# A change to a kernel

A Trainium2 kernel in Tile. Each change is traced through the code before it is run; then its result is given, and at the end why.

## The inputs

From the reference program:

~~~python
kernel_name = 'mk_seq_preln_d2_jaxref_r8_1abd85'
~~~

The reference program's inputs, by name, type and shape:

~~~text
L0_attn_z: float32 [2, 1024, 128]
L0_attn_wq: float32 [128, 64]
L0_attn_wk: float32 [128, 64]
L0_attn_wv: float32 [128, 64]
L0_attn_fcq_w: float32 [64, 1024]
L0_attn_fcq_b: float32 [1024]
L0_attn_fck_w: float32 [64, 1024]
L0_attn_fck_b: float32 [1024]
L0_attn_fcv_w: float32 [64, 1024]
L0_attn_fcv_b: float32 [1024]
L0_attn_fco_w: float32 [1024, 128]
L0_attn_fco_b: float32 [128]
L0_ffn_router_w: float32 [8, 128]
L0_ffn_up_proj: float32 [8, 128, 256]
L0_ffn_down_proj: float32 [8, 128, 128]
L1_attn_W_kv_down: float32 [128, 128]
L1_attn_W_k_up: float32 [128, 128]
L1_attn_W_v_up: float32 [128, 128]
L1_attn_W_q: float32 [128, 128]
L1_attn_W_q_rope: float32 [128, 32]
L1_attn_W_k_rope: float32 [128, 32]
L1_attn_W_o: float32 [128, 128]
L1_ffn_Wr1: float32 [128, 32]
L1_ffn_br1: float32 [32]
L1_ffn_Wr2: float32 [32, 8]
L1_ffn_br2: float32 [8]
L1_ffn_Ws1: float32 [128, 512]
L1_ffn_bs1: float32 [512]
L1_ffn_Ws2: float32 [512, 128]
L1_ffn_bs2: float32 [128]
L1_ffn_We1: float32 [8, 128, 512]
L1_ffn_be1: float32 [8, 512]
L1_ffn_We2: float32 [8, 512, 128]
L1_ffn_be2: float32 [8, 128]
~~~

## The kernel

This version passes the check below. Parts that the changes do not touch are left out, as marked.

~~~python
import math
from contextlib import ExitStack
import concourse.bass as bass
import concourse.tile as tile
from concourse import mybir
# ... lines 6 to 11 stand in the diff
ET = mybir.EngineType
P = 128
C = 128
NB = 2
T = 1024
NT = T // P
QB = 512
NQB = T // QB
TPB = QB // P
H0, D0 = 16, 64
# ... lines 22 to 27 stand in the diff
    return ap.to_broadcast(list(shape))
@with_exitstack
def two_layers(ctx, tc, a, out):
    nc = tc.nc
    const = ctx.enter_context(tc.tile_pool(name="const", bufs=1))
    psum = {}
    def enter_psum(stack, ns, nt, na):
        for k, bufs in (("s", ns), ("t", nt), ("a", na)):
            psum[k] = stack.enter_context(tc.tile_pool(name=f"ps{k}", bufs=bufs, space=bass.MemoryType.PSUM))
    small = ctx.enter_context(tc.tile_pool(name="small", bufs=4))
    def wide():
        return psum["s"].tile([P, 2 * QB], F32, tag="s", name="ps_s")
    def bank():
        return psum["t"].tile([P, QB], F32, tag="t", name="ps_t")
    def acc_bank():
# ... lines 43 to 49 stand in the diff
        xb = const.tile([P, NT, C], F32, tag=f"x{b}", name=f"x{b}")
        src = a["x"][b].rearrange("(t p) c -> p t c", p=P)
        for n in range(NQB):
            nc.sync.dma_start(out=xb[:, n * TPB:(n + 1) * TPB, :], in_=src[:, n * TPB:(n + 1) * TPB, :])
        xs.append(xb)
    ident = const.tile([P, P], F32, tag="ident", name="ident")
    make_identity(nc, ident)
    ones_row = const.tile([1, P], F32, tag="ones_row", name="ones_row")
# ... lines 58 to 66 stand in the diff
        for t in range(NT):
            nc.vector.bn_stats(stats[:, t, :], xb[:, t, :])
            nc.vector.bn_aggr(mv[:, t, :], stats[:, t, :])
            if t % 2 == 1:
                yield
        std = small.tile([P, NT], F32, tag="std", name="std", bufs=2)
# ... lines 73 to 79 stand in the diff
                yield
# ... lines 81 to 87 stand in the diff
            nc.scalar.copy(lnT[:, n * 2 * P:(n + 1) * 2 * P], ps[:, :2 * P])
    def layernorm_T(b, pool):
        got = []
# ... lines 91 to 109 stand in the diff
        def pick(values, tag):
            m, r = t2(f"r_m{tag}"), t2(f"r_k{tag}")
            eq, hot = t3("r_eq"), t3(f"r_h{tag}")
            nc.vector.tensor_reduce(m[:, :, 0], values, AX.X, ALU.max)
            nc.vector.tensor_tensor(eq, values, bc(m, shape), ALU.is_equal)
            nc.vector.tensor_tensor(eq, eq, rank3, ALU.mult)
            nc.vector.tensor_reduce(r[:, :, 0], eq, AX.X, ALU.max)
# ... lines 117 to 125 stand in the diff
            nc.scalar.activation(g2, den, AF.Exp, scale=0.5)
            nc.vector.tensor_scalar(den, g2, 1.0, None, ALU.add)
            nc.vector.reciprocal(g1, den)
            nc.vector.tensor_tensor(g2, g2, g1, ALU.mult)
        else:
            nc.vector.tensor_tensor(den, m1, m2, ALU.add)
# ... lines 132 to 137 stand in the diff
        gT = pool.tile([NE, T], F32, tag="gT", name="gT", bufs=2)
        for n in range(NQB):
            ps = bank()
            for q in range(TPB):
# ... lines 142 to 147 stand in the diff
            nc.tensor.transpose(ps[:, q * P:(q + 1) * P], oT[:, q * P:(q + 1) * P], ident)
        xv = xs[b][:, n * TPB:(n + 1) * TPB, :].rearrange("p t c -> p (t c)")
        nc.vector.tensor_tensor(xv, ps, xv, ALU.add)
    def run_skewed(steps, skew):
        waiting = []
        for first, second in steps:
            got = first()
            waiting.append((second, got))
            if len(waiting) > skew:
                f, g = waiting.pop(0)
                f(g)
        for f, g in waiting:
            f(g)
    with ExitStack() as st:
        enter_psum(st, 2, 3, 1)
        w0 = st.enter_context(tc.tile_pool(name="w0", bufs=1))
        a0 = st.enter_context(tc.tile_pool(name="a0", bufs=1))
        dr = st.enter_context(tc.tile_pool(name="dr0", bufs=2, space=bass.MemoryType.DRAM))
        NP = H0 // 2
        wqk = load(w0, "wqk", [C, 2 * D0], a["wqk"], nc.scalar)
        wv = load(w0, "wv", [C, D0], a["wv"], nc.scalar)
        fcqk = w0.tile([P, H0 * D0], F32, tag="fcqk", name="fcqk")
        for h, k in enumerate(("fcq", "fck")):
            nc.scalar.dma_start(out=fcqk[h * D0:(h + 1) * D0, :], in_=a[k][:D0, :])
        fcv = load(w0, "fcv", [D0, H0 * D0], a["fcv"][:D0, :], nc.scalar)
        bias = {}
        for k in "qkv":
            bias[k] = load(w0, f"b{k}", [P, NP], a[f"fc{k}"][D0:D0 + 1, :].rearrange("o (j p) -> p (o j)", p=P),
# ... lines 176 to 185 stand in the diff
            lnT = got[0]
            zqk = a0.tile([P, T], F32, tag="zqk", name="zqk", bufs=2)
            zv = a0.tile([P, NT, D0], F32, tag="zv", name="zv", bufs=2)
            lat[b] = zqk, zv
            for n in range(NQB):
                yield
                cols = slice(n * QB, (n + 1) * QB)
                ps = bank()
                nc.tensor.matmul(ps, wqk, lnT[:, cols], start=True, stop=True)
                nc.vector.tensor_copy(zqk[:, cols], ps)
            yield
            ps = bank()
            for t in range(NT):
                nc.tensor.matmul(ps[:, t * D0:(t + 1) * D0], lnT[:, t * P:(t + 1) * P], wv, start=True, stop=True)
            nc.scalar.copy(zv.rearrange("p t d -> p (t d)"), ps)
        def output_weights():
            fcvT = w0.tile([P, NP, D0], F32, tag="fcvT", name="fcvT")
            ps = bank()
            for j in range(NP):
                nc.tensor.transpose(ps[:, j * D0:(j + 1) * D0], fcv[:, j * P:(j + 1) * P], ident[:D0, :D0])
            nc.vector.tensor_copy(fcvT.rearrange("p j d -> p (j d)"), ps)
            for n in range(2):
                yield
                ps = bank()
                for q in range(NP // 2):
                    j = n * NP // 2 + q
                    for h in range(2):
                        rows = slice(h * D0, (h + 1) * D0)
# ... lines 214 to 216 left out
        def output_bias():
# ... lines 218 to 221 left out
            row = w0.tile([1, C], F32, tag="obrow", name="obrow")
# ... lines 223 to 229 left out
        def project_qk(b, pr, n):
# ... lines 231 to 234 left out
            z, cols = lat[b][0], slice(n * QB, (n + 1) * QB)
            got = []
            for h in range(2):
                ps = bank()
                rows = slice(h * D0, (h + 1) * D0)
# ... lines 240 to 245 left out
        N = len(units)
        probs, probsT, sums, recips, accs, aoTs = {}, {}, {}, {}, {}, {}
        def scores(i):
            b, pr, qt = units[i]
            qk = pairs[b, pr]
            s = [wide(), wide()]
            for n in range(2):
                for h in range(2):
                    rows = slice(h * D0, (h + 1) * D0)
# ... lines 255 to 261 left out
        def exponentials(i, s, nmx):
            b, pr, qt = units[i]
# ... lines 264 to 275 left out
        def scale(key, rs):
# ... lines 277 to 279 left out
            rows = small.tile([2 * NT, P], F32, tag="rsT0", name="rsT0", bufs=2)
            nc.scalar.copy(rows, ps[:2 * NT, :P])
            r = a0.tile([P, T], F32, tag="recip", name="recip", bufs=2)
            flat = dr.tile([2, T], F32, tag="flat", name="flat")
# ... lines 284 to 298 left out
        def values(i):
            b, pr, qt = units[i]
# ... lines 301 to 303 left out
            acc, zv = accs[key], lat[b][1]
            cols = slice(qt % TPB * P, (qt % TPB + 1) * P)
# ... lines 306 to 315 left out
        def project_out(b, t0, nt, js):
# ... lines 317 to 322 left out
            xv = xs[b][:, t0:t0 + nt, :].rearrange("p t c -> p (t c)")
            nc.vector.tensor_tensor(xv, ps[:, :nt * C], xv, ALU.add)
        with tc.manual_schedule(engines={ET.PE, ET.DVE, ET.Activation}):
# ... lines 326 to 332 left out
            for i in range(N + 3):
# ... lines 334 to 359 left out
                b, pr, qt = units[i]
# ... lines 361 to 378 left out
    w1 = ctx.enter_context(tc.tile_pool(name="w1", bufs=1))
    wkv = load(w1, "wkv", [C, C], a["w_kv_down"], nc.sync)
    wqk1 = {}
    for k in "qk":
        w = w1.tile([C, 3, 2, 64], F32, tag=f"w{k}1", name=f"w{k}1")
        for g in range(2):
            src = a[f"w{k}1"][g]
            nc.sync.dma_start(out=w[:, g, :, :32], in_=src[:, :64].rearrange("c (o d) -> c o d", o=2))
            for o in range(2):
                nc.sync.dma_start(out=w[:, g, o, 32:], in_=src[:, 64:96])
                nc.sync.dma_start(out=w[:, 2, o, g * 32:(g + 1) * 32], in_=src[:, 96:128])
        wqk1[k] = w
    wv1 = load(w1, "wv1", [C, H1 * D1], a["w_v_up"], nc.sync)
    wo1 = load(w1, "wo1", [H1 * D1, C], a["w_o"], nc.sync)
    cosT = w1.tile([P, T], F32, tag="cosT", name="cosT")
    sinT = w1.tile([P, T], F32, tag="sinT", name="sinT")
    hmask = w1.tile([P, 4], F32, tag="hmask", name="hmask")
    for o in range(2):
        rows, rot = slice(o * 64, o * 64 + 32), slice(o * 64 + 32, o * 64 + 64)
        nc.gpsimd.memset(cosT[rows, :], 1.0)
        nc.gpsimd.memset(sinT[rows, :], 0.0)
        nc.sync.dma_start(out=cosT[rot, :], in_=a["c_rope"][:32, :])
        nc.sync.dma_start(out=sinT[rot, :], in_=a["c_rope"][32:, :])
        nc.sync.dma_start(out=hmask[rows, :], in_=a["c_hmask"][:32, :4])
        nc.gpsimd.memset(hmask[rot, :], 1.0)
# ... lines 404 to 420 stand in the diff
            rps = bank()
            for t in range(NT):
                nc.tensor.matmul(rps[:, t * NE:(t + 1) * NE], lnT[:, t * P:(t + 1) * P], router0,
                                 start=True, stop=True)
            gT = top2(rps[:, :NT * NE].rearrange("p (t e) -> p t e", e=NE), f0, False)
            for n in range(NQB):
                cols = slice(n * QB, (n + 1) * QB)
                acc = acc_bank()
                def first(e):
                    s, gb = wide(), bank()
                    for i in range(2):
                        nc.tensor.matmul(s[:, i * QB:(i + 1) * QB], up0[:, e, i * P:(i + 1) * P],
                                         lnT[:, cols], start=True, stop=True)
                    nc.tensor.matmul(gb, sel[:, e, :], gT[:, cols], start=True, stop=True)
                    h = f0.tile([P, QB], F32, tag="h", name="h", bufs=4)
                    nc.scalar.activation(h, s[:, :QB], AF.Silu)
                    nc.vector.tensor_tensor(h, h, s[:, QB:], ALU.mult)
                    nc.vector.tensor_tensor(h, h, gb, ALU.mult)
                    return h
                def second(h, e):
                    nc.tensor.matmul(acc, down0[:, e, :], h, start=(e == 0), stop=(e == NE - 1))
                run_skewed([(lambda e=e: first(e), lambda h, e=e: second(h, e)) for e in range(NE)], 1)
                oT = f0.tile([C, QB], F32, tag="oT", name="oT", bufs=2)
                nc.scalar.copy(oT, acc)
                add_transposed(b, n, oT)
# ... lines 446 to 457 stand in the diff
            lnT = got[0]
            ckv = a1.tile([C, T], F32, tag="ckv", name="ckv")
            for n in range(NQB):
                yield
                cols = slice(n * QB, (n + 1) * QB)
                ps = bank()
# ... lines 464 to 471 stand in the diff
                for n in range(NQB):
                    yield
                    cols = slice(n * QB, (n + 1) * QB)
                    rot = a1.tile([P, QB], F32, tag="rot", name="rot", bufs=2)
                    for m, dst, table in ((2, rot, sinT), (0, o[0][:, cols], cosT), (1, o[1][:, cols], cosT)):
                        ps = bank()
                        nc.tensor.matmul(ps, w[:, m, :], src[:, cols], start=True, stop=True)
# ... lines 479 to 495 stand in the diff
        def short(i):
            return i < N and units[i][1] < TPB
        def scores(i):
            b, qt, pr = units[i]
            nk = (qt + 1) * P
            if short(i):
                both = wide()
                s = [both[:, h * QB:(h + 1) * QB] for h in range(2)]
            else:
                s = [wide(), wide()]
            for n in range((nk + QB - 1) // QB):
# ... lines 507 to 514 stand in the diff
            nmx = small.tile([P, 1], F32, tag="nmx", name="nmx", bufs=4)
            nc.vector.tensor_tensor_reduce(s[:, :nk], s[:, :nk], cmask[:, T - nk:], -1.0, 3e38,
                                           ALU.add, ALU.min, nmx)
            return nmx
        def exponentials(i, s, nmx):
            b, qt, pr = units[i]
            nk = (qt + 1) * P
            if pr == 0:
                sums[b, qt] = small.tile([P, H1], F32, tag="ssum1", name="ssum1", bufs=2)
            p = a1.tile([P, 2, T], F32, tag="p", name="p", bufs=2)
            probs[i] = p
            for h in range(2):
                head = pr // 4 * 8 + h * 4 + pr % 4
                nc.scalar.activation(p[:, h, :nk], s[h][:, :nk], AF.Exp, bias=nmx[h], scale=-1.0,
                                     accum_out=sums[b, qt][:, head:head + 1])
        def blocks(i):
            return [(h, j) for h in range(2) for j in range(units[i][1] + 1)]
        def fill(i, f):
            ps = bank()
            for c, (h, j) in enumerate(blocks(i)[4 * f:4 * f + 4]):
                nc.tensor.transpose(ps[:, c * P:(c + 1) * P], probs[i][:, h, j * P:(j + 1) * P], ident)
            return ps
        def evict(i, f, ps, copy):
            n = min(4, len(blocks(i)) - 4 * f)
            copy(probsT[i][:, 4 * f:4 * f + n, :], ps[:, :n * P].rearrange("p (j q) -> p j q", q=P))
        def reciprocals(key):
            rs = small.tile([P, H1], F32, tag="rs1", name="rs1", bufs=2)
            nc.vector.reciprocal(rs, sums.pop(key))
            full = small.tile([P, H1, D1], F32, tag="rsw1", name="rsw1", bufs=2)
            nc.vector.tensor_copy(full, bc(rs.unsqueeze(2), [P, H1, D1]))
            return full
        def spread(key, full):
            ps = bank()
            nc.tensor.matmul(ps[:, :P], full.rearrange("p h d -> p (h d)"), ident, start=True, stop=True)
            r = small.tile([P, P], F32, tag="recip1", name="recip1", bufs=2)
            nc.scalar.copy(r, ps[:, :P])
            recips[key] = r
        def values(i):
            b, qt, pr = units[i]
            if pr == 0:
                accs[b, qt] = acc_bank()
            acc = accs[b, qt]
# ... lines 557 to 563 stand in the diff
            if pr == 7:
                aoT = small.tile([H1 * D1, P], F32, tag="ao1", name="ao1", bufs=2)
                nc.vector.tensor_tensor(aoT, acc[:, :P], recips.pop((b, qt)), ALU.mult)
                outs[b, qt] = aoT
        def project_out(b, qt):
            ps = bank()
            nc.tensor.matmul(ps[:, :C], outs.pop((b, qt)), wo1, start=True, stop=True)
# ... lines 571 to 582 stand in the diff
                issued[i] = s, [maximum(i, s[0]), maximum(i, s[1])]
            for i in range(N + 3):
                ends = units[i - 1][:2] if 1 <= i <= N and units[i - 1][2] == 7 else None
                ahead = short(i) and short(i + 1)
                if i < N and i not in issued:
                    if ahead:
                        issue(i)
                    else:
                        s = scores(i)
                if ahead:
                    issue(i + 1)
                ps = []
                if 1 <= i <= N:
                    nf = (len(blocks(i - 1)) + 3) // 4
                    probsT[i - 1] = a1.tile([P, 2 * NT, P], F32, tag="pT", name="pT", bufs=2)
                    for f in range(nf):
                        ps.append(fill(i - 1, f))
                        if f == 0 and not short(i - 1):
                            evict(i - 1, 0, ps[0], nc.scalar.copy)
                if i < N:
# ... lines 603 to 608 left out
                if ps:
                    del probs[i - 1]
                    if short(i - 1):
                        turn = nf == 1 and i % 2 == 0
                        evict(i - 1, 0, ps[0], nc.scalar.copy if turn else nc.vector.tensor_copy)
                        if nf > 1:
                            evict(i - 1, 1, ps[1], nc.scalar.copy)
                    else:
                        for f in range(1, nf):
                            evict(i - 1, f, ps[f], nc.scalar.copy if f == 3 else nc.vector.tensor_copy)
                if 2 <= i <= N + 1:
                    values(i - 2)
                    if units[i - 2] == (0, NT - 1, 7):
                        spread_values(1)
                if ends:
# ... lines 624 to 693 stand in the diff
        return np.asarray(v).reshape(1, -1)
    def rotary(w):
        w = np.asarray(w)
        return [w, w[:, DR // 2:], w[:, :DR // 2]]
    def heads_and_rotary(w, r):
        w = np.asarray(w)
        return np.stack([np.concatenate([w[:, g * 64:(g + 1) * 64], *rotary(r)], 1) for g in range(2)])
    a0 = {k: np.asarray(i[f"L0_attn_{k}"]) for k in
          ("z", "wq", "wk", "wv", "fcq_w", "fcq_b", "fck_w", "fck_b", "fcv_w", "fcv_b", "fco_w", "fco_b")}
    f1 = {k: np.asarray(i[f"L1_ffn_{k}"]) for k in
          ("Wr1", "br1", "Wr2", "br2", "Ws1", "bs1", "Ws2", "bs2", "We1", "be1", "We2", "be2")}
    a = {
        "x": a0["z"], "wqk": np.concatenate([a0["wq"], a0["wk"]], 1), "wv": a0["wv"],
        "fco_w": a0["fco_w"], "fco_b": row(a0["fco_b"]),
        "router_w": np.asarray(i["L0_ffn_router_w"]).T,
        "up_proj": i["L0_ffn_up_proj"], "down_proj": i["L0_ffn_down_proj"],
# ... lines 710 to 712 left out
        "wr1": f1["Wr1"], "br1": f1["br1"].reshape(-1, 1),
# ... lines 714 to 725 left out
    hmask = np.zeros((64 + DR, 8), f)
# ... lines 727 to 745 left out
~~~

## The check

Each version is built for the chip and then run in the instruction-level simulator with its race detector on. The run must end, and the outputs must be finite and agree with the reference within bounds. A version can fail by a data race, a semaphore race, a deadlock, NaN or inf, wrong values, a read of memory that it has not written, or a refusal by the build. The simulator fills memory that was never written with NaN and refuses most reads of bytes that still belong to an earlier tile. Tile gives a tile its slot at its first write; tiles of one tag take their slots in the order in which the code first writes them, while other ready work may be reordered; a deadlock over slots is found when the kernel is built.

## Change 1, to the kernel above

~~~diff
--- before.py
+++ after.py
@@ -6,6 +6,8 @@
 from concourse._compat import with_exitstack
 from concourse.masks import make_identity
 F32 = mybir.dt.float32
+I32 = mybir.dt.int32
+U32 = mybir.dt.uint32
 AF = mybir.ActivationFunctionType
 ALU = mybir.AluOpType
 AX = mybir.AxisListType
@@ -22,6 +24,7 @@
 H1, D1, DR = 16, 8, 32
 NE = 8
 NI = 4
+NS = (2 * T - NE) // P + NE
 EPS = 1e-5
 NEG = -1e30
 def bc(ap, shape):
@@ -43,7 +46,8 @@
         return psum["a"].tile([P, QB], F32, tag="a", name="ps_a")
     def load(pool, name, shape, src, eng):
         t = pool.tile(list(shape), F32, tag=name, name=name)
-        eng.dma_start(out=t, in_=src)
+        eng.dma_start(out=t if len(src.shape) == 2 else t.rearrange("p (a b) -> p a b", b=src.shape[-1])
+                      if len(shape) == 2 else t, in_=src)
         return t
     xs = []
     for b in range(NB):
@@ -58,9 +62,15 @@
     nc.vector.memset(ones_row, 1.0)
     eps_col = const.tile([P, 1], F32, tag="eps_col", name="eps_col")
     nc.vector.memset(eps_col, EPS)
-    sel = const.tile([NE, NE, P], F32, tag="sel", name="sel")
+    upper = load(const, "upper", [P, P], a["c_causal"], nc.scalar)
+    nc.vector.tensor_scalar(upper, upper, 0.0, None, ALU.is_lt)
+    ones = const.tile([P, P], F32, tag="ones", name="ones")
+    nc.vector.memset(ones, 1.0)
+    late0 = ctx.enter_context(ExitStack())
+    f0w = late0.enter_context(tc.tile_pool(name="f0w", bufs=1, side="right"))
+    sel = f0w.tile([NE, NE, P], F32, tag="sel", name="sel")
     nc.vector.tensor_copy(sel, bc(ident[:NE, :NE].unsqueeze(2), [NE, NE, P]))
-    def layernorm_steps(b, pool, got, bufs=2):
+    def layernorm_steps(b, pool, got, bufs=2, tag="lnT", keep=None):
         xb = xs[b]
         stats = small.tile([P, NT, 6], F32, tag="bnst", name="bnst", bufs=2)
         mv = small.tile([P, NT, 2], F32, tag="bnmv", name="bnmv", bufs=2)
@@ -73,7 +83,7 @@
         nc.scalar.activation(std, mv[:, :, 1], AF.Sqrt, bias=eps_col)
         rstd = small.tile([P, NT], F32, tag="rstd", name="rstd", bufs=2)
         nc.vector.reciprocal(rstd, std)
-        lnT = pool.tile([C, T], F32, tag="lnT", name="lnT", bufs=bufs)
+        lnT = pool.tile([C, T], F32, tag=tag, name=tag, bufs=bufs)
         got.append(lnT)
         for n in range(NT // 2):
             if n:
@@ -81,7 +91,7 @@
             ps = bank()
             for q in range(2):
                 t = n * 2 + q
-                y = small.tile([P, C], F32, tag="lny", name="lny", bufs=3)
+                y = keep[:, t, :] if keep is not None else small.tile([P, C], F32, tag="lny", name="lny", bufs=3)
                 nc.vector.tensor_scalar(y, xb[:, t, :], mv[:, t, 0:1], rstd[:, t:t + 1],
                                         ALU.subtract, ALU.mult)
                 nc.tensor.transpose(ps[:, q * P:(q + 1) * P], y, ident)
@@ -91,19 +101,18 @@
         for _ in layernorm_steps(b, pool, got):
             pass
         return got[0]
-    def top2(logits_ps, pool, softmax_of_top):
+    def picks(lg, softmax_of_top, got):
         shape = [P, NT, NE]
         def t3(tag):
             return small.tile(shape, F32, tag=tag, name=tag, bufs=1)
         def t2(tag):
             return small.tile([P, NT, 1], F32, tag=tag, name=tag, bufs=1)
-        lg = t3("r_lg")
-        nc.vector.tensor_copy(lg, logits_ps)
         mx, ssum, rs = t2("r_mx"), t2("r_sum"), t2("r_rs")
         nc.vector.tensor_reduce(mx[:, :, 0], lg, AX.X, ALU.max)
         nc.vector.tensor_tensor(lg, lg, bc(mx, shape), ALU.subtract)
         pr = t3("r_pr")
         nc.scalar.activation(pr, lg, AF.Exp)
+        yield
         nc.vector.tensor_reduce(ssum[:, :, 0], pr, AX.X, ALU.add)
         nc.vector.reciprocal(rs, ssum)
         nc.vector.tensor_tensor(pr, pr, bc(rs, shape), ALU.mult)
@@ -117,9 +126,11 @@
             nc.vector.tensor_tensor(hot, eq, bc(r, shape), ALU.is_equal)
             return m, hot
         m1, hot1 = pick(pr, "1")
+        yield
         rest = t3("r_rest")
         nc.vector.scalar_tensor_tensor(rest, hot1, -2.0, pr, ALU.mult, ALU.add)
         m2, hot2 = pick(rest, "2")
+        yield
         g1, g2, den = t2("r_g1"), t2("r_g2"), t2("r_den")
         if softmax_of_top:
             nc.vector.tensor_tensor(den, m2, m1, ALU.subtract)
@@ -132,6 +143,15 @@
             nc.vector.reciprocal(den, den)
             nc.vector.tensor_tensor(g1, m1, den, ALU.mult)
             nc.vector.tensor_tensor(g2, m2, den, ALU.mult)
+        got += [hot1, hot2, g1, g2]
+    def top2(logits_ps, pool, softmax_of_top):
+        got = []
+        lg = small.tile([P, NT, NE], F32, tag="r_lg", name="r_lg", bufs=1)
+        nc.vector.tensor_copy(lg, logits_ps)
+        for _ in picks(lg, softmax_of_top, got):
+            pass
+        hot1, hot2, g1, g2 = got
+        shape = [P, NT, NE]
         nc.vector.tensor_tensor(hot1, hot1, bc(g1, shape), ALU.mult)
         nc.vector.tensor_tensor(hot2, hot2, bc(g2, shape), ALU.mult)
         nc.vector.tensor_tensor(hot1, hot1, hot2, ALU.add)
@@ -142,6 +162,49 @@
                 nc.tensor.transpose(ps[:NE, q * P:(q + 1) * P], hot1[:, n * TPB + q, :], ident)
             nc.vector.tensor_copy(gT[:, n * QB:(n + 1) * QB], ps[:NE, :])
         return gT
+    def places(hot1, hot2, got):
+        shape = [P, NT, NE]
+        hot = small.tile(shape, F32, tag="s_hot", name="s_hot", bufs=1)
+        nc.vector.tensor_tensor(hot, hot1, hot2, ALU.add)
+        flat = hot.rearrange("p t e -> p (t e)")
+        n = NT * NE
+        ps = bank()
+        nc.tensor.matmul(ps[:, :n], upper, flat, start=True, stop=False)
+        for d in range(1, NT):
+            nc.tensor.matmul(ps[:, d * NE:n], ones, flat[:, :n - d * NE], start=False, stop=(d == NT - 1))
+        total = bank()
+        nc.tensor.matmul(total[:, :n], ones, flat, start=True, stop=True)
+        yield
+        count = small.tile([P, NE, 1], F32, tag="s_cnt", name="s_cnt", bufs=1)
+        nc.vector.tensor_reduce(count[:, :, 0], total[:, :n].rearrange("p (t e) -> p e t", e=NE), AX.X, ALU.add)
+        pos = small.tile(shape, F32, tag="s_pos", name="s_pos", bufs=1)
+        nc.vector.tensor_copy(pos, ps[:, :n].rearrange("p (t e) -> p t e", e=NE))
+        square = [P, NE, NE]
+        wide_e = small.tile(square, F32, tag="s_sq", name="s_sq", bufs=1)
+        tiles = small.tile([P, NE], F32, tag="s_tl", name="s_tl", bufs=1)
+        upto = small.tile([P, 1, NE], F32, tag="s_up", name="s_up", bufs=1)
+        nc.vector.tensor_tensor(wide_e, bc(count, square), bc(steps128.unsqueeze(1), square), ALU.is_gt)
+        nc.vector.tensor_reduce(tiles, wide_e, AX.X, ALU.add)
+        nc.vector.tensor_tensor(wide_e, bc(tiles.unsqueeze(1), square), before, ALU.mult)
+        nc.vector.tensor_reduce(upto[:, 0, :], wide_e, AX.X, ALU.add)
+        yield
+        base = small.tile([P, 1, NE], F32, tag="s_bs", name="s_bs", bufs=1)
+        nc.vector.tensor_tensor(base[:, 0, :], upto[:, 0, :], tiles, ALU.subtract)
+        nc.vector.scalar_tensor_tensor(pos, bc(base, shape), float(P), pos, ALU.mult, ALU.add)
+        rows = small.tile([P, 2, NT], F32, tag="s_rw", name="s_rw", bufs=1)
+        for k, h in enumerate((hot1, hot2)):
+            nc.vector.tensor_tensor(hot, h, pos, ALU.mult)
+            nc.vector.tensor_reduce(rows[:, k, :], hot, AX.X, ALU.add)
+        row = small.tile([P, 2, NT], U32, tag="s_ru", name="s_ru", bufs=2)
+        nc.vector.tensor_copy(row, rows)
+        yield
+        ge = small.tile([1, NS, NE], F32, tag="s_ge", name="s_ge", bufs=1)
+        ef = small.tile([1, NS], F32, tag="s_ef", name="s_ef", bufs=1)
+        ei = small.tile([1, NS], I32, tag="s_ei", name="s_ei", bufs=2)
+        nc.vector.tensor_tensor(ge, bc(nth.unsqueeze(2), [1, NS, NE]), bc(upto[:1], [1, NS, NE]), ALU.is_ge)
+        nc.vector.tensor_reduce(ef, ge, AX.X, ALU.add)
+        nc.vector.tensor_scalar(ei, ef, float(NE - 1), None, ALU.min)
+        got += [row, ei]
     def add_transposed(b, n, oT):
         ps = bank()
         for q in range(TPB):
@@ -176,10 +239,16 @@
                            nc.sync)
         fco = load(w0, "fco", [P, NP, C], a["fco_w"].rearrange("(j p) c -> p j c", p=P), nc.scalar)
         fco_b = load(w0, "fco_b", [1, C], a["fco_b"], nc.scalar)
+        steps128 = const.tile([P, NE], F32, tag="steps128", name="steps128")
+        before = const.tile([P, NE, NE], F32, tag="before", name="before")
+        nth = const.tile([1, NS], F32, tag="nth", name="nth")
         router0 = load(const, "router0", [C, NE], a["router_w"], nc.gpsimd)
         rank3 = load(const, "rank3", [P, NT, NE], a["c_rank"], nc.gpsimd)
-        up0 = load(const, "up0", [C, NE, 2 * P], a["up_proj"].rearrange("e c d -> c e d"), nc.gpsimd)
-        down0 = load(const, "down0", [P, NE, C], a["down_proj"].rearrange("e d c -> d e c"), nc.gpsimd)
+        nc.vector.tensor_scalar(steps128, rank3[:, 0, :], -float(P), float(P * NE), ALU.mult, ALU.add)
+        nc.vector.tensor_tensor(before, bc(rank3[:, :1, :], [P, NE, NE]), rank3.rearrange("p e r -> p r e"), ALU.is_ge)
+        nc.gpsimd.iota(nth, [[1, NS]], base=0, channel_multiplier=0, allow_small_or_imprecise_dtypes=True)
+        up0 = load(f0w, "up0", [C, NE, 2 * P], a["up_proj"].rearrange("e c d -> c e d"), nc.gpsimd)
+        down0 = load(f0w, "down0", [P, NE, C], a["down_proj"].rearrange("e d c -> d e c"), nc.gpsimd)
         def latents(b):
             got = []
             yield from layernorm_steps(b, a0, got)
@@ -404,17 +473,6 @@
     cmask = w1.tile([P, T], F32, tag="cmask", name="cmask")
     nc.gpsimd.memset(cmask[:, :T - P], 0.0)
     nc.sync.dma_start(out=cmask[:, T - P:], in_=a["c_causal"])
-    wr1 = load(w1, "wr1", [C, 32], a["wr1"], nc.gpsimd)
-    br1 = load(w1, "br1", [32, 1], a["br1"], nc.gpsimd)
-    wr2 = load(w1, "wr2", [33, NE], a["wr2"], nc.gpsimd)
-    bs1 = load(w1, "bs1", [P, NI], a["bs1"], nc.gpsimd)
-    be1 = load(w1, "be1", [P, NE, NI], a["be1"], nc.gpsimd)
-    bs2 = load(w1, "bs2", [C, 1], a["bs2"], nc.gpsimd)
-    be2 = load(w1, "be2", [NE, C], a["be2"], nc.gpsimd)
-    ws1 = load(w1, "ws1", [C, NI * P], a["ws1"], nc.gpsimd)
-    ws2 = load(w1, "ws2", [P, NI, C], a["ws2"].rearrange("(i p) c -> p i c", p=P), nc.gpsimd)
-    we1 = load(w1, "we1", [C, NE, NI * P], a["we1"].rearrange("e c d -> c e d"), nc.gpsimd)
-    we2 = load(w1, "we2", [P, NE * NI, C], a["we2"].rearrange("e (i p) c -> p (e i) c", p=P), nc.gpsimd)
     with tc.tile_pool(name="f0", bufs=1) as f0:
         for b in range(NB):
             lnT = layernorm_T(b, f0)
@@ -446,12 +504,163 @@
     for k in "sta":
         psum.pop(k)
     late.close()
+    late0.close()
+    enter_psum(ctx, 2, 3, 1)
+    w2 = ctx.enter_context(tc.tile_pool(name="w2", bufs=1, side="right"))
+    wr1 = load(w2, "wr1", [C, 32], a["wr1"], nc.gpsimd)
+    br1 = load(w2, "br1", [32, 1], a["br1"], nc.gpsimd)
+    wr2 = load(w2, "wr2", [33, NE], a["wr2"], nc.gpsimd)
+    bs1 = load(w2, "bs1", [P, NI], a["bs1"], nc.gpsimd)
+    be1 = load(w2, "be1", [P, NE * NI], a["be1"].rearrange("p e i -> p (e i)"), nc.gpsimd)
+    be2 = load(w2, "be2", [P, NE * C], bc(a["be2"].rearrange("(o e) c -> o (e c)", o=1), [P, NE * C]), nc.gpsimd)
+    bs2 = load(w2, "bs2", [P, C], bc(a["bs2"].rearrange("c o -> o c"), [P, C]), nc.gpsimd)
+    ws1 = load(w2, "ws1", [C, NI * P], a["ws1"], nc.gpsimd)
+    ws2 = load(w2, "ws2", [P, NI, C], a["ws2"].rearrange("(i p) c -> p i c", p=P), nc.gpsimd)
+    we1 = load(w2, "we1", [C, NE * NI * P], a["we1"].rearrange("e c d -> c e d"), nc.gpsimd)
+    we2 = load(w2, "we2", [P, NE * NI * C], a["we2"].rearrange("e (i p) c -> p (e i) c", p=P), nc.gpsimd)
+    f1 = ctx.enter_context(tc.tile_pool(name="f1", bufs=1, side="right"))
+    dr1 = ctx.enter_context(tc.tile_pool(name="dr1", bufs=1, space=bass.MemoryType.DRAM))
+    slots, results = [], []
+    for b in range(NB):
+        slots.append(dr1.tile([NS * P, C], F32, tag="slots", name="slots", bufs=NB))
+        results.append(dr1.tile([NS * P, C], F32, tag="results", name="results", bufs=NB))
+        flat = slots[b].rearrange("(p r) c -> p (r c)", p=P)
+        for c0 in range(0, NS * C, T - P):
+            w = min(T - P, NS * C - c0)
+            nc.sync.dma_start(out=flat[:, c0:c0 + w], in_=cmask[:, :w])
+    norms, gains, rows_of, tiles_of = {}, {}, {}, {}
+    def route1(b, pool):
+        got = []
+        y = pool.tile([P, NT, C], F32, tag="y", name="y", bufs=1)
+        yield from layernorm_steps(b, pool, got, 1, "lnT1", y)
+        norms[b] = lnT = got[0]
+        nc.gpsimd.tensor_tensor(xs[b], xs[b], bc(bs2.unsqueeze(1), [P, NT, C]), ALU.add)
+        logits = small.tile([P, NT, NE], F32, tag="r_lg", name="r_lg", bufs=1)
+        for n in range(NQB):
+            yield
+            r1 = f1.tile([33, QB], F32, tag="r1", name="r1", bufs=1)
+            nc.gpsimd.memset(r1[32:33, :], 1.0)
+            cols = slice(n * QB, (n + 1) * QB)
+            ps = bank()
+            nc.tensor.matmul(ps[:32, :], wr1, lnT[:, cols], start=True, stop=True)
+            nc.vector.tensor_scalar(r1[:32, :], ps[:32, :], br1, 0.0, ALU.add, ALU.max)
+            yield
+            rps = bank()
+            for q in range(TPB):
+                nc.tensor.matmul(rps[:, q * NE:(q + 1) * NE], r1[:, q * P:(q + 1) * P], wr2,
+                                 start=True, stop=True)
+            nc.vector.tensor_copy(logits[:, n * TPB:(n + 1) * TPB, :],
+                                  rps[:, :TPB * NE].rearrange("p (t e) -> p t e", e=NE))
+        got = []
+        yield from picks(logits, True, got)
+        hot1, hot2, g1, g2 = got
+        gains[b] = g = small.tile([P, 2, NT], F32, tag="s_g", name="s_g", bufs=NB)
+        for k, gk in enumerate((g1, g2)):
+            nc.vector.tensor_copy(g[:, k, :], gk[:, :, 0])
+        yield
+        got = []
+        yield from places(hot1, hot2, got)
+        rows_of[b], tiles_of[b] = row, _ = got
+        for t in range(NT):
+            for k in range(2):
+                nc.gpsimd.indirect_dma_start(
+                    out=slots[b], out_offset=bass.IndirectOffsetOnAxis(ap=row[:, k, t:t + 1], axis=0),
+                    in_=y[:, t, :], in_offset=None)
+    def experts1(b):
+        _, vals = nc.values_load_multi_w_load_instructions(
+            tiles_of[b], engines={ET.PE, ET.DVE, ET.Activation}, min_val=0, max_val=NE - 1,
+            skip_runtime_bounds_check_because="a count that is limited to NE - 1")
+        got, xT, h, hT = [], {}, {}, {}
+        for s0 in range(0, NS, TPB):
+            n = min(TPB, NS - s0)
+            back = f1.tile([P, TPB, C], F32, tag="back", name="back", bufs=2)
+            nc.sync.dma_start(out=back[:, :n, :],
+                              in_=slots[b][s0 * P:(s0 + n) * P, :].rearrange("(t p) c -> p t c", p=P))
+            got.append(back)
+        def turn(s0):
+            n = min(TPB, NS - s0)
+            ps = bank()
+            for q in range(n):
+                nc.tensor.transpose(ps[:, q * P:(q + 1) * P], got[s0 // TPB][:, q, :], ident)
+            xT[s0] = f1.tile([C, TPB * P], F32, tag="xT1", name="xT1", bufs=2)
+            nc.scalar.copy(xT[s0][:, :n * P], ps[:, :n * P])
+        yield
+        turn(0)
+        for i in range(NS + 2):
+            yield
+            if i < NS:
+                ps = bank()
+                nc.tensor.matmul(ps, xT[i // TPB * TPB][:, i % TPB * P:(i % TPB + 1) * P],
+                                 we1[:, bass.ds(vals[i] * (NI * P), NI * P)], start=True, stop=True)
+                h[i] = f1.tile([P, NI * P], F32, tag="h1", name="h1", bufs=2)
+                nc.vector.tensor_copy(h[i], ps)
+                if i % TPB == TPB - 1 and i + 1 < NS:
+                    turn(i + 1)
+            if 1 <= i <= NS:
+                ps = bank()
+                for f in range(NI):
+                    nc.tensor.transpose(ps[:, f * P:(f + 1) * P], h[i - 1][:, f * P:(f + 1) * P], ident)
+                hT[i - 1] = f1.tile([P, NI * P], F32, tag="hT1", name="hT1", bufs=2)
+                for f in range(NI):
+                    nc.scalar.activation(hT[i - 1][:, f * P:(f + 1) * P], ps[:, f * P:(f + 1) * P], AF.Silu,
+                                         bias=be1[:, bass.ds(vals[i - 1] * NI + f, 1)])
+            if i >= 2:
+                ps = bank()
+                for f in range(NI):
+                    nc.tensor.matmul(ps[:, :C], hT[i - 2][:, f * P:(f + 1) * P],
+                                     we2[:, bass.ds((vals[i - 2] * NI + f) * C, C)],
+                                     start=(f == 0), stop=(f == NI - 1))
+                o = f1.tile([P, C], F32, tag="o1", name="o1", bufs=3)
+                nc.vector.tensor_tensor(o, ps[:, :C], be2[:, bass.ds(vals[i - 2] * C, C)],
+                                        ALU.add)
+                nc.sync.dma_start(out=results[b][(i - 2) * P:(i - 1) * P, :], in_=o)
+    def combine1(b):
+        z = []
+        for t in range(NT):
+            z.append([f1.tile([P, C], F32, tag="z", name="z", bufs=8) for _ in range(2)])
+            for k in range(2):
+                nc.gpsimd.indirect_dma_start(
+                    out=z[t][k], out_offset=None, in_=results[b],
+                    in_offset=bass.IndirectOffsetOnAxis(ap=rows_of[b][:, k, t:t + 1], axis=0))
+        for t in range(NT):
+            if t % 2 == 0:
+                yield
+            xv = xs[b][:, t, :]
+            for k in range(2):
+                nc.vector.scalar_tensor_tensor(xv, z[t][k], gains[b][:, k, t:t + 1], xv, ALU.mult, ALU.add)
+            if t % TPB == TPB - 1:
+                n = t // TPB
+                nc.sync.dma_start(
+                    out=out[b, n * QB:(n + 1) * QB, :].rearrange("(t p) c -> p t c", p=P),
+                    in_=xs[b][:, n * TPB:(n + 1) * TPB, :])
+    def shared1(b, pool):
+        hs = {}
+        for n in range(NQB):
+            cols = slice(n * QB, (n + 1) * QB)
+            for i2 in range(NI // 2):
+                s = wide()
+                for i in (0, 1):
+                    f = 2 * i2 + i
+                    nc.tensor.matmul(s[:, i * QB:(i + 1) * QB], ws1[:, f * P:(f + 1) * P], norms[b][:, cols],
+                                     start=True, stop=True)
+                hs[i2] = pool.tile([P, 2, QB], F32, tag="hs", name="hs", bufs=4)
+                for i in (0, 1):
+                    f = 2 * i2 + i
+                    nc.scalar.activation(hs[i2][:, i, :], s[:, i * QB:(i + 1) * QB], AF.Silu, bias=bs1[:, f:f + 1])
+                yield
+            ps = bank()
+            for q in range(TPB):
+                for f in range(NI):
+                    nc.tensor.matmul(ps[:, q * C:(q + 1) * C], hs[f // 2][:, f % 2, q * P:(q + 1) * P], ws2[:, f, :],
+                                     start=(f == 0), stop=(f == NI - 1))
+            xv = xs[b][:, n * TPB:(n + 1) * TPB, :].rearrange("p t c -> p (t c)")
+            nc.vector.tensor_tensor(xv, ps, xv, ALU.add)
+            yield
     with ExitStack() as st:
-        enter_psum(st, 2, 3, 1)
         a1 = st.enter_context(tc.tile_pool(name="a1", bufs=1))
-        vx = a1.tile([P, NT, 4, 160], F32, tag="vx", name="vx")
+        vx = a1.tile([P, NT, 4, 104], F32, tag="vx", name="vx")
         nc.gpsimd.memset(vx, 0.0)
-        qTs, kTs, ckvs, kms = {}, {}, {}, {}
+        qTs, kTs, ckvs, qms = {}, {}, {}, {}
         def prepare(b):
             got = []
             yield from layernorm_steps(b, a1, got, 1)
@@ -464,8 +673,8 @@
                 nc.tensor.matmul(ps, wkv, lnT[:, cols], start=True, stop=True)
                 nc.scalar.copy(ckv[:, cols], ps)
             ckvs[b] = ckv
-            for k, src, scale, keep, bufs in (("k", ckv, 1.0, kTs, 1),
-                                              ("q", lnT, 1.0 / math.sqrt(D1 + DR), qTs, 2)):
+            for k, src, scale, keep, bufs in (("k", ckv, 1.0, kTs, 2),
+                                              ("q", lnT, 1.0 / math.sqrt(D1 + DR), qTs, 1)):
                 w = wqk1[k].rearrange("c m o d -> c m (o d)")
                 o = [a1.tile([P, T], F32, tag=f"{k}{g}", name=f"{k}{g}", bufs=bufs) for g in range(2)]
                 keep[b] = o
@@ -479,17 +688,23 @@
                         nc.vector.scalar_tensor_tensor(dst, ps, scale, table[:, cols], ALU.mult, ALU.mult)
                     for g in range(2):
                         nc.gpsimd.tensor_tensor(o[g][:, cols], o[g][:, cols], rot, ALU.add)
-        def mask_keys(b, pr):
-            km = a1.tile([P, T], F32, tag="km", name="km", bufs=8)
-            nc.gpsimd.tensor_scalar(km, kTs[b][pr // 4], hmask[:, pr % 4:pr % 4 + 1], 1.0, ALU.mult, ALU.mult)
-            kms[b, pr] = km
+        def mask_queries(b, qt):
+            qm = a1.tile([P, 8, P], F32, tag="qm", name="qm", bufs=2)
+            for g in range(2):
+                nc.gpsimd.tensor_tensor(qm[:, g * 4:(g + 1) * 4, :],
+                                        bc(qTs[b][g][:, qt * P:(qt + 1) * P].unsqueeze(1), [P, 4, P]),
+                                        bc(hmask.unsqueeze(2), [P, 4, P]), ALU.mult)
+            qms[b, qt] = qm
         def spread_values(b):
-            for t in range(NT):
+            for n in range(NQB):
                 ps = bank()
-                nc.tensor.matmul(ps[:, :H1 * D1], ckvs[b][:, t * P:(t + 1) * P], wv1, start=True, stop=True)
-                nc.vector.tensor_copy(
-                    vx[:, t].rearrange("p g (h x) -> p g h x", x=40)[:, :, :, :D1],
-                    ps[:, :H1 * D1].rearrange("p (g h d) -> p g h d", g=4, d=D1))
+                for q in range(TPB):
+                    t = n * TPB + q
+                    nc.tensor.matmul(ps[:, q * P:(q + 1) * P], ckvs[b][:, t * P:(t + 1) * P], wv1,
+                                     start=True, stop=True)
+                for h in range(4):
+                    nc.vector.tensor_copy(vx[:, n * TPB:(n + 1) * TPB, :, h * 32:h * 32 + D1],
+                                          ps.rearrange("p (t g h d) -> p t g h d", t=TPB, g=4, d=D1)[:, :, :, h, :])
         units = [(b, qt, pr) for b in range(NB) for qt in range(NT) for pr in range(8)]
         N = len(units)
         probs, probsT, sums, recips, accs, outs = {}, {}, {}, {}, {}, {}
@@ -507,8 +722,8 @@
                 w = min(QB, nk - n * QB)
                 for h in range(2):
                     rows = slice(h * 64, h * 64 + 64)
-                    nc.tensor.matmul(s[h][:, n * QB:n * QB + w], qTs[b][pr // 4][rows, qt * P:(qt + 1) * P],
-                                     kms[b, pr][rows, n * QB:n * QB + w], start=True, stop=True)
+                    nc.tensor.matmul(s[h][:, n * QB:n * QB + w], qms[b, qt][rows, pr, :],
+                                     kTs[b][pr // 4][rows, n * QB:n * QB + w], start=True, stop=True)
             return s
         def maximum(i, s):
             nk = (units[i][1] + 1) * P
@@ -557,7 +772,7 @@
             for j in range(qt + 1):
                 for h in range(2):
                     g = pr // 4 * 2 + h
-                    nc.tensor.matmul(acc[g * 32:(g + 1) * 32, :P], vx[:, j, g, pr % 4 * 32:(pr % 4 + 1) * 32],
+                    nc.tensor.matmul(acc[g * 32:(g + 1) * 32, :P], vx[:, j, g, pr % 4 * 24:pr % 4 * 24 + 32],
                                      probsT[i][:, h * (qt + 1) + j, :],
                                      start=(pr % 4 == 0 and j == 0), stop=(pr % 4 == 3 and j == qt))
             del probsT[i]
@@ -571,12 +786,11 @@
             xv = xs[b][:, qt, :]
             nc.vector.tensor_tensor(xv, ps[:, :C], xv, ALU.add)
         with tc.manual_schedule(engines={ET.PE, ET.DVE, ET.Activation, ET.Pool}):
-            for _ in prepare(0):
-                pass
-            for pr in range(8):
-                mask_keys(0, pr)
+            left = sum(1 for _ in prepare(0))
+            mask_queries(0, 0)
             spread_values(0)
             steps = prepare(1)
+            routing, experts = route1(0, f1), experts1(0)
             issued = {}
             def issue(i):
                 s = scores(i)
@@ -624,70 +838,40 @@
                     spread(ends, full)
                 if i >= 3 and units[i - 3][2] == 7:
                     project_out(*units[i - 3][:2])
+                if N // 2 + 3 <= i < N // 2 + 32:
+                    next(routing, None)
+                elif i >= N // 2 + 34:
+                    next(experts, None)
                 if i < N:
                     b, qt, pr = units[i]
-                    if b == 0 and qt >= 3 and i % 2:
+                    if b == 0 and qt >= 3 and i % 2 and (left > 2 or (qt, pr) > (NT - 2, 5)):
                         next(steps, None)
-                    if b == 0 and qt == NT - 1:
-                        if pr == 0:
-                            for _ in steps:
-                                pass
-                        mask_keys(1, pr)
-    late2 = ctx.enter_context(ExitStack())
-    enter_psum(late2, 2, 2, 2)
-    with tc.tile_pool(name="f1", bufs=1) as f1:
-        for b in range(NB):
-            lnT = layernorm_T(b, f1)
-            r1 = f1.tile([33, T], F32, tag="r1", name="r1", bufs=2)
-            nc.gpsimd.memset(r1[32:33, :], 1.0)
-            for n in range(NQB):
-                cols = slice(n * QB, (n + 1) * QB)
-                ps = bank()
-                nc.tensor.matmul(ps[:32, :], wr1, lnT[:, cols], start=True, stop=True)
-                nc.vector.tensor_scalar(r1[:32, cols], ps[:32, :], br1, 0.0, ALU.add, ALU.max)
-            rps = bank()
-            for t in range(NT):
-                nc.tensor.matmul(rps[:, t * NE:(t + 1) * NE], r1[:, t * P:(t + 1) * P], wr2,
-                                 start=True, stop=True)
-            gT = top2(rps[:, :NT * NE].rearrange("p (t e) -> p t e", e=NE), f1, True)
-            for n in range(NQB):
-                cols = slice(n * QB, (n + 1) * QB)
-                acc = acc_bank()
-                nc.tensor.matmul(acc, be2, gT[:, cols], start=True, stop=False)
-                gates = {}
-                def first(e, i2):
-                    w, bias = (ws1, bs1) if e == NE else (we1[:, e], be1[:, e])
-                    s = wide()
-                    for i in (0, 1):
-                        f = 2 * i2 + i
-                        nc.tensor.matmul(s[:, i * QB:(i + 1) * QB], w[:, f * P:(f + 1) * P], lnT[:, cols],
-                                         start=True, stop=True)
-                    if e < NE and i2 == 0:
-                        ps = bank()
-                        nc.tensor.matmul(ps, sel[:, e, :], gT[:, cols], start=True, stop=True)
-                        gates[e] = f1.tile([P, QB], F32, tag="gb", name="gb", bufs=2)
-                        nc.vector.tensor_copy(gates[e], ps)
-                    h = f1.tile([P, 2, QB], F32, tag="h1", name="h1", bufs=4)
-                    for i in (0, 1):
-                        f = 2 * i2 + i
-                        nc.scalar.activation(h[:, i, :], s[:, i * QB:(i + 1) * QB], AF.Silu,
-                                             bias=bias[:, f:f + 1])
-                        if e < NE:
-                            nc.vector.tensor_tensor(h[:, i, :], h[:, i, :], gates[e], ALU.mult)
-                    return h
-                def second(h, e, i2):
-                    for i in (0, 1):
-                        f = 2 * i2 + i
-                        w = ws2[:, f, :] if e == NE else we2[:, e * NI + f, :]
-                        nc.tensor.matmul(acc, w, h[:, i, :], start=False, stop=(e == NE - 1 and f == NI - 1))
-                run_skewed([(lambda e=e, i2=i2: first(e, i2), lambda h, e=e, i2=i2: second(h, e, i2))
-                            for e in (NE, *range(NE)) for i2 in range(NI // 2)], 1)
-                oT = f1.tile([C, QB], F32, tag="oT1", name="oT1", bufs=2)
-                nc.vector.tensor_scalar(oT, acc, bs2, None, ALU.add)
-                add_transposed(b, n, oT)
-                nc.sync.dma_start(
-                    out=out[b, n * QB:(n + 1) * QB, :].rearrange("(t p) c -> p t c", p=P),
-                    in_=xs[b][:, n * TPB:(n + 1) * TPB, :])
+                        left -= 1
+                    if (b, qt, pr) == (0, NT - 1, 4):
+                        for _ in steps:
+                            pass
+                    if pr == 5 and (b, qt) != (NB - 1, NT - 1):
+                        mask_queries(*((b, qt + 1) if qt + 1 < NT else (b + 1, 0)))
+    with tc.tile_pool(name="f2", bufs=1) as f2, tc.manual_schedule(engines={ET.PE, ET.DVE, ET.Activation, ET.Pool}):
+        def run(*steps):
+            for g in steps:
+                next(g, None)
+        routing, first, second = route1(1, f2), shared1(0, f2), shared1(1, f2)
+        run(routing)
+        for _ in range(7):
+            run(experts, routing, first)
+        run(routing, routing, routing)
+        for _ in range(7):
+            run(second, routing)
+        for _ in range(8):
+            run(routing)
+        last, before_last = experts1(1), combine1(0)
+        for _ in range(6):
+            run(before_last, last)
+        for _ in last:
+            pass
+        for _ in combine1(1):
+            pass
 def _arrays(i):
     import numpy as np
     def row(v):
~~~

### Trace

1. Hunks, in order.
   - New dtypes, and `NS = (2*T - NE)//P + NE` = 2040//128 + 8 = 23.
   - `load` reshapes a 2-D tile for a 3-D source.
   - New const `upper`, `ones`; `sel`, `up0`, `down0` move to right-side pool `f0w`.
   - `layernorm_steps` gains `tag` and `keep`; `top2` is split into generator `picks`.
   - `places` computes slot rows and tile experts; `steps128`, `before`, `nth` feed it.
   - FFN weights move to `w2`; new pools `f1`, `dr1` (`slots`, `results`).
   - New `route1`, `experts1`, `combine1`, `shared1`.
   - `vx` goes from 160 to 104 wide; queries are masked instead of keys; k has 2 bufs, q 1.
   - The tail becomes another manual schedule.

2. Pools and PSUM. `late.close()`, `late0.close()`, then `enter_psum(ctx, 2, 3, 1)`: 2·2+3+1 = 8 banks, exactly all of them. `f0w` is the only printed right-side pool when it closes; `w2` and `f1` follow it there.
   SBUF during attention, in bytes per partition:
   - const about 10944, w1 16928
   - w2 41824 (we1 and we2 16384 each, be2 4096)
   - f1 32256
   - a1 91136 (vx 13312, lnT 4096, ckv 4096, k 16384, q 8192, rot 4096, qm 8192, p 16384, pT 16384)

   The sum is 193088. About 208 KiB is usable, so about 19,700 remain for `small`, whose printed tags come to roughly 11000. It fits by more than 5 KiB, unseen tags aside.

3. Does the `vx` packing still isolate heads? Values sit at 32h..32h+8 and the window is 24r..24r+32. For r=0 it is [0,32), holding h0 only. For r=1 it is [24,56), holding h1 at offset 8. For r=3 it is [72,104), holding h3 at offset 24, with h2 ending at 72. The offset is always 8r, as before. The copy is [P,4,4,8] on both sides. Closed.

4. Query masking. `qm[:, g*4+j]` is q_g times hmask column j, and `scores` takes `qms[b, qt][rows, pr, :]` with `kTs[b][pr // 4]`, so the product is unchanged. With q at one buffer, can `prepare(1)` overwrite q of batch 0 too early? Yields: layernorm 4+3, ckv 2, k 2, q 2 = 13. The gate `left > 2` permits 11 calls, stopping at the yield before k's n=1. The next call is i=55 (qt 6, pr 7), after `mask_queries(0,7)` at i=53, and q is written only later. At (0,7,4) the steps are drained; `mask_queries(1,0)` comes at (0,7,5). The q reuse waits only on Pool work traced before it. `qm` with 2 slots reuses that of qt-1, whose last scores are already traced.

5. Routing arithmetic. `upper` is 1 where the causal mask is negative, k>q; as lhsT it sums k<m, an exclusive prefix. The shifted `ones` matmuls add tile t-d for d=1..7 onto columns already started. `pick` needs positive distinct ranks; the contents of `c_rank` are not printed, but 8-e gives `steps128` = 128e and tiles = ceil(count/128). `before[i,j]` is rank[j] >= rank[i], so `upto` is inclusive and `base` exclusive. Sums of ceilings reach at most 23 = NS. `ge` counts experts with upto <= s, and the min with 7 covers empty trailing tiles. Rows are distinct integers below 2944, exact in fp32.

6. Slots: `places` holds `ps` and `total` over a yield, with only three "t" banks. Routing starts at i=67, after `project_out(0,7)` at i=66. The sixteenth call, i=82, takes the two banks; their readers come at the end of iteration 83. There blocks(82) with qt=2 is 6, so nf=2 and both fills precede their evictions in the trace: four live tiles for three slots. Is that a cycle? PE's `fill(82,0)` takes the third slot. `evict(82,0)` on DVE needs that fill alone, and earlier DVE work (`maximum`) rests on scores that PE issued before the fills. It frees the slot for `fill(82,1)`, which ACT evicts. Slots come from a free pool, so the held `ps` does not have to be next. Lines 603 to 608 are left out; on the printed lines no cycle forms.

7. Routing needs 18 yields, 19 calls, and 29 are given (67..95), so `tiles_of[0]` exists when experts start at i=98. There are 33 expert calls for 26 yields; batch 0 finishes there. For batch 1, 1+7+3+7+8 = 26 routing calls suffice. `norms[1]` is set at the eighth call, before `second` starts after the eleventh. `shared1` has 6 yields, the last after all its work, and gets 7 calls.

8. `back` has two bufs while six DMAs are traced before any reader. SP is not in the manual set; load 2 waits for `turn(0)`, which needs load 0 only. Result DMAs are not tied to a later load, so there is no cycle. `h1`, `hT1`, `xT1` each hold at most two live tiles: `hT[i-1]` is written beside `hT[i-2]`, with `hT[i-3]` read in the previous step.

9. `z`: 16 gathers on Pool with 8 slots, and Pool is in manual order. The ninth gather waits for DVE's use of `z[0]`. DVE work traced before that depends on no later Pool instruction. `before_last` finishes in 5 of 6 calls, so `combine1(1)` also gets its slots.

10. Reads of unwritten bytes. `slots` columns 0..2943 are zeroed by widths 896·3+256 from `cmask[:, :w]`, all in its zero region. `results` rows are written for all 23 tiles (i-2 = 0..22). `r1` row 32 has its memset for each n. `be2` and `bs2` are broadcast over P. Scatter, load, store and gather go through tracked tiles, so completion waits separate them; the Trainium skill's DMA page says queue order alone would not.

11. Expert values. we1 slice e·512..+512, be1 column e·4+f, we2 at (e·4+f)·128, be2 at e·128: all match the loaded layouts, the largest end being 4096. Gate times (output + be2), plus shared and bs2, equals the former sum. In `shared1` each column group completes before the next `start` clears bits in that bank, which the PSUM page of the Trainium skill allows.

12. Legality. PSUM is read by DVE and ACT only; the Pool operands (`xs`, `bs2`, `qm`, `hmask`) are in SBUF. `values_load_multi_w_load_instructions` keeps 23 values on each of three engines. The Trainium skill does not say how many registers an engine has, so this stays open.

13. Weighing. Nothing printed fails. The riskiest new access is the pair of banks held over the yield in `places`; `evict(i - 1, 0, ...)`, depending on its own fill alone, closes it. Residual risk is a slot deadlock or a build refusal over registers. The forecast is a pass.

Verdict before the run: it passes the check (chance of passing: 77 in 100).

### Result

The version passed the check.

## Why change 1 passed

A near version deadlocked:

~~~text
DeadlockException: Deadlock detected!
Tile q0_10575 (needed by I-10686, InstTensorScalarPtr from kernel.py::688) is waiting for a slot of tag 'q0' (without tag= or offset=, a tile's tag is its name) of pool 'a1' (bufs=1); all of that tag's slots are held by q0_8948.
Tile ps_t_10710 (needed by I-10711, InstMatmult from kernel.py::750) is waiting for a slot of tag 't' of pool 'pst' (bufs=3); all of that tag's slots are held by ps_t_10684, ps_t_10687, ps_t_10705.
If the tiles on a line above must be live at the same time, raise bufs= for their tag or give some of them another tag.
  line 926, in kernel: with tile.TileContext(nc) as tc:
~~~

From that version to this one:

~~~diff
--- before.py
+++ after.py
@@ -787,6 +787,5 @@
             nc.vector.tensor_tensor(xv, ps[:, :C], xv, ALU.add)
         with tc.manual_schedule(engines={ET.PE, ET.DVE, ET.Activation, ET.Pool}):
-            for _ in prepare(0):
-                pass
+            left = sum(1 for _ in prepare(0))
             mask_queries(0, 0)
             spread_values(0)
@@ -846,6 +845,7 @@
                 if i < N:
                     b, qt, pr = units[i]
-                    if b == 0 and qt >= 3 and i % 2:
+                    if b == 0 and qt >= 3 and i % 2 and (left > 2 or (qt, pr) > (NT - 2, 5)):
                         next(steps, None)
+                        left -= 1
                     if (b, qt, pr) == (0, NT - 1, 4):
                         for _ in steps:
~~~

The place most likely to break is the one-slot `q0`/`q1`: `("q", lnT, 1.0 / math.sqrt(D1 + DR), qTs, 1)`. Batch 1's first write needs batch 0's slot, and that slot is free only after `mask_queries(0, 7)`, traced at i=53, has read it on Pool.

`prepare` has 4+3+2+2+2 = 13 yields, so `left` starts at 13. The gate `left > 2` lets 11 calls through, at i=25 to 45. The twelfth waits for i=55, and the thirteenth, at i=57, writes q. The read is therefore traced before the write.

The near version lacks the gate, so its thirteenth call falls at i=49. DVE then needs `q0` while `q0_8948` is still held, and the read that would free it stands later in Pool's manual order, behind `nc.gpsimd.tensor_tensor(o[g][:, cols], o[g][:, cols], rot, ALU.add)`, which needs that very write. The message names `q0_10575` waiting on `q0_8948`. The three held `ps_t` tiles are likely the consequence: with DVE stalled, they are not evicted, and PE stops. The message does not name the reader; the code points to `mask_queries`.

Deciding rule, from the code and the message: under a manual schedule, a one-slot tile's next write must be traced after the previous tile's last read when that read stands, in its engine's order, behind work that needs the write. Tile found this while building, so nothing reaches a chip.

The trace in hindsight. Step 4 decided it: it counted 13 yields, 11 gated calls, i=53 for the last batch 0 mask and i=55 for the next call, and all recount correctly. The SBUF sum of 193088, the 18 routing yields and the 33 expert calls also hold.

Step 13 ranked the two banks held in `places` as the riskiest access; the near run shows the q slot to be the closer risk, already closed in step 4. Step 6 rested partly on left-out lines, step 2 on unseen tags and step 5 on unprinted `c_rank` contents. The pass settles for the builder and simulator the slot doubt of step 6 and the register count of step 12; for the chip, not run.

To carry over. When a change cuts a tag to one slot and refills it from a generator interleaved in a manual schedule, count the yields and check that the trip of the refill's first write comes after the trip that traces the old tile's last read on another engine.
